# A change to a kernel

A Trainium2 kernel in raw Bass. Each change is traced through the code before it is run; then its result is given, and at the end why.

## The inputs

From the reference program:

~~~python
kernel_name = 'mk_gps_d1_gnn_r16_01db31'
~~~

The reference program's inputs, by name, type and shape:

~~~text
x: float32 [3125, 256]
src: int32 [53125]
dst: int32 [53125]
edge_weight: float32 [53125]
L0_gnn_W: float32 [256, 256]
L0_gnn_b: float32 [256]
L0_mix_Wq: float32 [256, 256]
L0_mix_Wk: float32 [256, 256]
L0_mix_Wv: float32 [256, 256]
L0_mix_Wm: float32 [256, 256]
L0_mix_W1: float32 [512, 512]
L0_mix_W2: float32 [512, 256]
L0_mix_g1: float32 [256]
L0_mix_b1: float32 [256]
L0_mix_g2: float32 [256]
L0_mix_b2: float32 [256]
L0_ffn_gate_w: float32 [256, 16]
L0_ffn_gate_b: float32 [16]
L0_ffn_w1: float32 [16, 256, 512]
L0_ffn_w2: float32 [16, 256, 512]
L0_ffn_w3: float32 [16, 512, 256]
~~~

## The kernel

This version passes the check below. Parts that the changes do not touch are left out, as marked.

~~~python
from contextlib import ExitStack
import concourse.bass as bass
from concourse import mybir
ALU = mybir.AluOpType
ACT = mybir.ActivationFunctionType
F32 = mybir.dt.float32
BF16 = mybir.dt.bfloat16
I32 = mybir.dt.int32
AX = mybir.AxisListType.X
DVE = (mybir.EngineType.DVE,)
PE = (mybir.EngineType.PE,)
SP = (mybir.EngineType.SP,)
P = 128
# ... lines 14 to 17 left out
def gps_layer(nc, x, src, dst, edge_weight, gnn_W, gnn_b, Wq, Wk, Wv, Wm, W1, W2, g1, b1, g2, b2,
              gate_w, gate_b, ew1, ew2, ew3, out):
    N, C = x.shape
# ... lines 21 to 25 left out
    NG = 13
    COLS = -(-E // P)
    GE = COLS // NG
    GT = GE
    LAST_ROW = E - (P - 1) * COLS
    BINS = NT
    CROSS = BINS - 1
    STEPS = GT + CROSS
    FIELDS = 3
# ... lines 35 to 42 stand in the diff
    RING = 4
    UNITS = GT // 2 + PAIRS
    HID = W1.shape[1]
    HC = HID // P
    NE = gate_w.shape[1]
    EH = ew1.shape[2]
    EHC = EH // P
    ETILES = (2 * N + NE * (P - 1)) // P
    HD = C // HEADS
# ... lines 52 to 58 stand in the diff
    with ExitStack() as ctx:
        def sb(name, shape, dt=F32):
            return ctx.enter_context(nc.sbuf_tensor(name, shape, dt))
        def sem(name):
            return ctx.enter_context(nc.semaphore(name))
        xnT = sb("xnT", [P, KC, NT * P])
        agg = sb("agg", [P, NT, C])
        arena = sb("arena", [P, 2 * GT * C])
        rows = [arena[:, h * GT * C:(h + 1) * GT * C].rearrange("p (t c) -> p t c", c=C) for h in range(2)]
        xn = arena[:, 0:NT * C].rearrange("p (t c) -> p t c", c=C)
        ident = sb("ident", [P, P])
        iota = sb("iota", [P, P])
        iota_all = sb("iota_all", [P, NT * P])
        before = sb("before", [P, P])
        after = sb("after", [P, P])
        ones = sb("ones", [P, P])
# ... lines 75 to 92 left out
        slots = sb("slots", [P, 2, NT], I32)
        slot_parts = sb("slot_parts", [P, 2, 2, NT], I32)
        token = sb("token", [P, NT, 2])
        token_tile = sb("token_tile", [P, ETILES])
        token_of = sb("token_of", [P, ETILES], I32)
        spare_row = sb("spare_row", [P, 1])
        gates = sb("gates", [P, 2, NT])
        owner = sb("owner", [1, ETILES], I32)
# ... lines 101 to 105 left out
        edge_i = sb("edge_i", [P, 2, COLS], I32)
        edge = sb("edge", [P, FIELDS, COLS])
        bin_f = edge_i[:, 1, :].bitcast(F32)
        in_bin = sb("in_bin", [P, BINS, GE])
        count = sb("count", [P, 1 + BINS * GE])
        in_tile = sb("in_tile", [P, CH, GT])
        record = [sb(f"record{k}", [P, CH, FIELDS, GT]) for k in range(2)]
        in_slot = [sb(f"in_slot{k}", [P, CH, P]) for k in range(2)]
        place_i = sb("place_i", [P, 3, GE], I32)
        place_f = sb("place_f", [P, GE])
# ... lines 116 to 130 stand in the diff
                at[0] = start
            a = arena[:, at[0]:at[0] + slots_ * width].rearrange("p (s c) -> p s c", c=width)
            at[0] += slots_ * width
            return a
        y_ring = ring(C, 2 * U, GT * C)
        k_neg = ring(C)
        keys_of = ring(C)
        assert at[0] <= 2 * GT * C
# ... lines 139 to 144 left out
        assert at[0] <= 2 * GT * C
# ... lines 146 to 156 left out
        assert e_end + NT * P <= 2 * GT * C
# ... lines 158 to 160 left out
        back_at = sb("back_at", [P, ETILES], I32)
# ... lines 162 to 169 left out
            for s in shape:
                n *= s
            a = arena[:, r_at[0]:r_at[0] + n]
            r_at[0] += n
            if len(shape) == 2:
                a = a.rearrange("p (a b) -> p a b", b=shape[1])
            return a if dt == F32 else a.bitcast(dt)
# ... lines 177 to 184 stand in the diff
        gnn_turned, gnnT_ready = sem("gnn_turned"), sem("gnnT_ready")
        xn_turned, xnT_kept, ky_made, y_kept, k_exp, k_ready = sem("xn_turned"), sem("xnT_kept"), sem("ky_made"), sem("y_kept"), sem("k_exp"), sem("k_ready")
# ... lines 187 to 193 stand in the diff
        ring_att, ring_msg, ring_msgT, ring_msgT_sb = sem("ring_att"), sem("ring_msg"), sem("ring_msgT"), sem("ring_msgT_sb")
        ring_mm, ring_n1, ring_n1T, ring_n1T_sb = sem("ring_mm"), sem("ring_n1"), sem("ring_n1T"), sem("ring_n1T_sb")
        ring_h, ring_h_sb, ring_h2, ring_h2_read = sem("ring_h"), sem("ring_h_sb"), sem("ring_h2"), sem("ring_h2_read")
        ring_x1 = sem("ring_x1")
        ring_n3, n3_stored, ring_n3T, ring_n3T_sb, ring_gate, logits_made = sem("ring_n3"), sem("n3_stored"), sem("ring_n3T"), sem("ring_n3T_sb"), sem("ring_gate"), sem("logits_made")
        ring_var = [sem(f"ring_var{n}") for n in range(3)]
        ring_std = [sem(f"ring_std{n}") for n in range(3)]
        logits_neg, exp_ready, choice_counts, choice_prefix, slots_ready = sem("logits_neg"), sem("exp_ready"), sem("choice_counts"), sem("choice_prefix"), sem("slots_ready")
        etiles_made, row_numbers, tile_numbers = sem("etiles_made"), sem("row_numbers"), sem("tile_numbers")
        places_made, tokens_summed, tokens_ready = sem("places_made"), sem("tokens_summed"), sem("tokens_ready")
        e_weights = [sem(f"e_weights{s}") for s in range(WS)]
        e_rows = [sem(f"e_rows{s}") for s in range(WS)]
        e_turned, e_feat, e_h1, e_h2, e_silu, e_hidden, e_out, e_out_sb = (
            sem("e_turned"), sem("e_feat"), sem("e_h1"), sem("e_h2"), sem("e_silu"), sem("e_hidden"), sem("e_out"), sem("e_out_sb"))
        e_added = sem("e_added")
        x1_stored, gates_made, gates_summed, gates_ready, out_written = sem("x1_stored"), sem("gates_made"), sem("gates_summed"), sem("gates_ready"), sem("out_written")
# ... lines 210 to 213 left out
        def tile_of(a, i, j):
            return a[:].rearrange("p (a b) c -> p a b c", b=U)[:, bass.ds(i, 1), j, :].rearrange("p a c -> p (a c)")
        def xnT_of(k, i, j):
            return xnT[:, k, :].rearrange("p (a b c) -> p a b c", b=U, c=P)[:, bass.ds(i, 1), j, :].rearrange("p a c -> p (a c)")
        def edges_of(a, g, k=None):
            first = g * GE + (0 if k is None else k * CH)
            return a[:, first:first + (GE if k is None else CH)]
        count_begin = count[:, 0:BINS * GE].rearrange("p (b c) -> p b c", c=GE)[:, :, 0]
        count_end = count[:, 1:1 + BINS * GE].rearrange("p (b c) -> p b c", c=GE)[:, :, GE - 1]
        x_tiles = x[0:(NT - 1) * P, :].rearrange("(t p) c -> p t c", p=P)
        def evictions(g, unit):
            return g * EVICTS + (2 * unit + 2 if unit < GT // 2 else GT + unit - GT // 2 + 1)
        def evictions_before(g, unit):
            return evictions(g, unit - RING) if unit >= RING else evictions(g - 1, unit - RING + UNITS)
        def bank_of(g, unit):
            return bank[(g * UNITS + unit) % RING]
        block = ctx.enter_context(nc.Block())
        @block.sync
        def _(sp):
# ... lines 233 to 250 left out
            for a, b in ((bias_row[:, 0, :], b2), (bias_row[:, 1, :], gnn_b)):
                sp.dma_start(a, b.rearrange("(a c) -> a c", a=1).to_broadcast([P, C])).then_inc(biases_loaded, 16)
            loads = [(wq[:, :, :], Wq.rearrange(chunks, p=P)), (wm[:, :, :], Wm.rearrange(chunks, p=P)),
                     (w1[:, :, :], W1.rearrange(chunks, p=P)),
                     (w2[:, :, :], W2.rearrange(chunks, p=P)), (gw[:, :, :], gate_w.rearrange(chunks, p=P)),
                     (g2r[:, :], g2.rearrange("(a c) -> a c", a=1).to_broadcast([P, C])),
                     (gate_row[:, :], gate_b.rearrange("(a c) -> a c", a=1).to_broadcast([P, NE]))]
# ... lines 258 to 288 left out
            def e_owner(q, s):
                return nc.values_load(owner[0:1, :].rearrange("p (a b) -> p a b", b=WS)[:, bass.ds(q, 1), s], engines=SP,
                                   min_val=0, max_val=NE - 1,
                                   skip_runtime_bounds_check_because="it is a minimum with NE - 1 of a count")
            def e_load_weights(e, s, kinds):
                for w, b, k in kinds:
                    sp.dma_start(w[s].rearrange("p (k n) -> p k n", k=k),
                                 b.rearrange("e (k p) n -> e p k n", p=P)[bass.ds(e, 1), :, :, :].rearrange("e p k n -> (e p) k n"))\
# ... lines 297 to 324 left out
        def _(act):
# ... lines 326 to 331 left out
                act.wait_ge(var_ready, i + 1)
                act.activation(x_root[:, 0, own], x_stat[:, own, 7], ACT.Sqrt, bias=epsc[:, 0:1]).then_inc(std_ready, 1)
            def slot_hot(g, k):
                act.wait_ge(places_ready, g + 1)
                if g * CHUNKS + k >= 2:
                    act.wait_ge(reordered, g * CHUNKS + k - 1)
                for c in range(CH):
# ... lines 339 to 344 stand in the diff
                    act.wait_ge(xn_turned, t + 1)
                    act.activation(xnT[:, :, t * P:(t + 1) * P], bank[j][:, 0:C].rearrange("p (k c) -> p k c", k=KC), ACT.Copy)\
                        .then_inc(xnT_kept, 1)
            x_roots(0)
            x_roots(1)
            act.wait_ge(gnn_turned, 1)
            act.activation(wky[:, :, C:2 * C], bank[6][:, :].rearrange("p (k n) -> p k n", k=KC), ACT.Copy).then_inc(gnnT_ready, 1)
            keep_turned(0)
            x_roots(2)
            slot_hot(0, 0)
            slot_hot(0, 1)
            x_roots(3)
            slot_hot(0, 2)
            x_roots(4)
            slot_hot(0, 3)
            for i in range(TURNS):
                for j in range(U):
                    t = i * U + j
                    act.wait_ge(ky_made, t + 1)
                    if i >= 1:
                        act.wait_ge(k_ready, t - U + 1)
                    act.activation(k_neg[:, j, :], bank[j][:, 0:C], ACT.Relu, scale=-1.0)
                    if i >= 2 and j == 0:
                        act.wait_ge(y_stored[i % 2], 16 * (i // 2))
                    act.activation(y_ring[:, (i % 2) * U + j, :], bank[j][:, C:2 * C], ACT.Copy).then_inc(y_kept, 1)
                    act.drain()
# ... lines 371 to 383 stand in the diff
                act.wait_ge(ring_qneg, ready(i * U + j))
                act.nop(nofuse=True)
                act.activation(neg[:, j, :], neg[:, j, :], ACT.Exp).then_inc(ring_qexp, 1)
            def copy_out(i, j, produced, b, to, done):
                act.wait_ge(produced, ready(i * U + j))
                act.nop(nofuse=True)
                act.activation(to, bank[b][:, 0:C], ACT.Copy).then_inc(done, 1)
# ... lines 391 to 396 left out
            def n1_turned(i, j):
                act.wait_ge(ring_n1T, ready(i * U + j))
                act.nop(nofuse=True)
                for k in range(KC):
                    last = act.activation(feat[:, j, k * P:(k + 1) * P], bank[j][:, k * P:(k + 1) * P], ACT.Identity,
                                          scale=g1c[:, k:k + 1], bias=b1c[:, k:k + 1])
# ... lines 403 to 407 left out
            def dense(i, past):
# ... lines 409 to 418 left out
                for j in range(U):
# ... lines 420 to 422 left out
                    if past is not None:
# ... lines 424 to 439 left out
            for c in range(2):
                act.wait_ge(etiles_made, c + 1)
                act.activation(numbered[:, c, :, 0, :], in_etile[:, c, :, :], ACT.Copy, scale=token[:, 0, 0:1]).then_inc(row_numbers, 1)
# ... lines 443 to 451 left out
        def _(pool):
# ... lines 453 to 455 left out
            pool.memset(agg[:, NT - 1, :], 0.0)
            pool.drain().then_inc(zero_pad, 1)
            pool.memset(epsc[:, :], LN_EPS)
            pool.memset(ones[:, :], 1.0)
            pool.memset(ident[:, :], 0.0)
            pool.memset(before[:, :], 1.0)
            pool.memset(after[:, :], 1.0)
# ... lines 463 to 471 stand in the diff
            pool.affine_select(out=before[:, :], in_=before[:, :], compare_op=ALU.is_gt, fill=0.0, base=0,
                               pattern=[[1, P]], channel_multiplier=-1)
            pool.affine_select(out=after[:, :], in_=after[:, :], compare_op=ALU.is_gt, fill=0.0, base=0,
                               pattern=[[-1, P]], channel_multiplier=1)
# ... lines 476 to 481 stand in the diff
            pool.iota(token[:, :, 0], [[0, NT]], base=0, channel_multiplier=1, allow_small_or_imprecise_dtypes=True)
            pool.iota(token[:, :, 1], [[1, NT]], base=1, channel_multiplier=0, allow_small_or_imprecise_dtypes=True)
            pool.iota(spare_row[:, :], [[0, 1]], base=N + P, channel_multiplier=1, allow_small_or_imprecise_dtypes=True)
            pool.wait_ge(biases_loaded, 32)
            pool.tensor_tensor(bias_row[:, 0, :], bias_row[:, 0, :], bias_row[:, 1, :], ALU.add)
            for i in range(TURNS):
                own = slice(i * U, (i + 1) * U)
                pool.wait_ge(xn_ready, i + 1)
                pool.tensor_tensor(agg[:, own, :], agg[:, own, :], xn[:, own, :], ALU.add)
                pool.drain()
                pool.tensor_tensor(agg[:, own, :], agg[:, own, :], bias_row[:, 0, :].unsqueeze(1).to_broadcast([P, U, C]), ALU.add)
            pool.drain().then_inc(base_ready, 1)
            def gather(g):
                h = g % 2
                pool.wait_ge(list_ready, g + 1)
                if g >= 2:
                    pool.wait_ge(met, (g - 1) * STEPS)
                for t in range(GT):
                    pool.indirect_dma_start(rows[h][:, t, :], None, y_rows,
                                            bass.IndirectOffsetOnAxis(ap=gather_i[h][:, t:t + 1], axis=0)).then_inc(gathered[h][t // GC], 16)
# ... lines 502 to 504 left out
            for g in range(NG):
                gather(g)
            for c in range(2):
                pool.wait_ge(etiles_made, c + 1)
                pool.tensor_tensor(numbered[:, c, :, 1, :], in_etile[:, c, :, :],
                                   token[:, :, 1].unsqueeze(2).to_broadcast([P, NT, ETILES]), ALU.mult).then_inc(tile_numbers, 1)
            def e_gather(n):
                pool.indirect_dma_start(e_x[:, n % WS, :], None, n3_rows, bass.IndirectOffsetOnAxis(ap=token_of[:, n:n + 1], axis=0))\
                    .then_inc(e_rows[n % WS], 16)
            def e_add(n):
# ... lines 515 to 517 left out
                pool.indirect_dma_start(sum_rows, bass.IndirectOffsetOnAxis(ap=back_at[:, n:n + 1], axis=0), e_y[:, n % 2, :], None,
                                        compute_op=ALU.add).then_inc(e_added, 16)
# ... lines 520 to 531 left out
        def _(pe):
# ... lines 533 to 536 left out
            def turn(j, a, b=None):
                for k in range(KC):
                    last = pe.transpose(bank[j if b is None else b][:, k * P:(k + 1) * P], a[:, j, k * P:(k + 1) * P], ident[:, :])
                return last
            def project(j, w, n):
                for k in range(KC):
                    last = pe.matmul(bank[j][:, 0:n], feat[:, j, k * P:(k + 1) * P], w[:, k, 0:n],
                                     start=(k == 0), stop=(k == KC - 1))
                return last
            pe.wait_ge(consts_ready, 1)
# ... lines 547 to 556 stand in the diff
                pe.wait_ge(slot_hot_ready, g * CHUNKS + k + 1)
                if k == 0:
                    pe.matmul(bins_of_tiles, ones[0:BINS, :], meets[:, :], start=True, stop=True)
                for c in range(CH):
# ... lines 561 to 566 stand in the diff
                    t = i * U + j
                    if i >= 1:
                        pe.wait_ge(k_ready, t - U + 1)
                        pe.wait_ge(y_kept, t - U + 1)
                    for k in range(KC):
                        last = pe.transpose(bank[j][:, k * P:(k + 1) * P], xn[:, t, k * P:(k + 1) * P], ident[:, :])
                    last.then_inc(xn_turned, 1)
            def project_ky(i):
# ... lines 575 to 580 left out
            def sum_xk(i):
                for j in range(U):
# ... lines 583 to 588 left out
                    for m in range(KC):
                        last = pe.matmul(bank[6][:, m:m + 1], keys_of[0:tokens, j, m * P:(m + 1) * P], ones[0:tokens, 0:1],
# ... lines 591 to 594 left out
            for m in range(KC):
                for k in range(KC):
                    last = pe.transpose(bank[6][:, k * C + m * P:k * C + (m + 1) * P], gnn_raw[:, m, k * P:(k + 1) * P], ident[:, :])
            last.then_inc(gnn_turned, 1)
            turn_xn(0)
            pe.wait_ge(gnnT_ready, 1)
            for i in range(TURNS):
                project_ky(i)
                if i == 0:
# ... lines 604 to 609 stand in the diff
                sum_xk(i)
                if i >= 1:
                    reorder(1, i - 1)
            pe.wait_ge(xk_ready, 1)
            for m in range(KC):
                for k in range(KC):
                    last = pe.matmul(bank[6][:, (m + 1) * P:(m + 2) * P], XK[:, k, m * P:(m + 1) * P], wv[:, k, m * P:(m + 1) * P],
                                     start=(k == 0), stop=(k == KC - 1))
            last.then_inc(kv_made, 1)
            def add_up(g):
                h = g % 2
                pe.wait_ge(list_ready, g + 1)
# ... lines 622 to 634 stand in the diff
                _, row_of = nc.values_load_multi_w_load_instructions(
                    cross_row[h][0:1, :], engines=PE, min_val=0, max_val=GT - 1,
                    skip_runtime_bounds_check_because="tiles are clipped when the list is made")
# ... lines 638 to 647 stand in the diff
                        reorder(g + 2, (b + 6) // 8)
            for g in range(NG):
                add_up(g)
            pe.wait_ge(weights_loaded, 16 * 11)
            pe.wait_ge(evicted, NG * EVICTS)
            pe.wait_ge(kvd_ready, 1)
            def query(i, j):
# ... lines 655 to 708 left out
            def dense(i, past):
                for j in range(U):
                    query(i, j)
                if past is not None:
# ... lines 713 to 721 left out
                for j in range(U):
# ... lines 723 to 725 left out
                    if past is not None:
# ... lines 727 to 739 left out
            pe.matmul(bank[7][:, 32:32 + NE], ones[:, :], tiny[:, 0, 0:NE], start=True, stop=True).then_inc(choice_prefix, 1)
# ... lines 741 to 757 left out
            def e_turn(n, q, s):
# ... lines 759 to 762 left out
                for k in range(KC):
                    last = pe.transpose(bank[4 + h][:, k * P:(k + 1) * P], e_x[:, s, k * P:(k + 1) * P], ident[:, :])
# ... lines 765 to 802 left out
        def _(dve):
# ... lines 804 to 816 left out
            def x_norm(i):
# ... lines 818 to 821 left out
                for t in range(i * U, (i + 1) * U):
                    last = dve.tensor_scalar(xn[:, t, :], agg[:, t, :], x_stat[:, t, 6:7], x_root[:, 1, t:t + 1],
                                             ALU.subtract, ALU.mult)
                last.then_inc(xn_ready, 1)
            def count_bins(g):
                dve.tensor_tensor(in_bin[:, :, :], edges_of(bin_f, g).unsqueeze(1).to_broadcast([P, BINS, GE]),
                                  iota[:, 0:BINS].unsqueeze(2).to_broadcast([P, BINS, GE]), ALU.is_equal)
                dve.drain()
                flat = in_bin[:, :, :].rearrange("p b c -> p (b c)")
                dve.tensor_tensor_scan(count[:, 1:1 + BINS * GE], flat, flat, 0.0, ALU.add, ALU.max).then_inc(counts_ready, 1)
            def find_places(g):
                dve.wait_ge(prefix_ready, g + 1)
                places = count[:, 1:1 + BINS * GE].rearrange("p (b c) -> p b c", c=GE)
                dve.scalar_tensor_tensor(places, cross_before.unsqueeze(2).to_broadcast([P, BINS, GE]), -1.0, places,
                                         ALU.add, ALU.add)
                dve.tensor_copy(ends[:, :], ends_col)
                dve.drain()
                dve.tensor_tensor(places, places, in_bin[:, :, :], ALU.mult)
                dve.tensor_scalar(meets[:, :], tile_start[:, :], ends[:, 0:1], None, ALU.is_ge)
                dve.drain()
                with nc.allow_low_precision(reason="each sum is one whole number and zeros"):
                    dve.tensor_reduce(place_i[:, 0, :], places.rearrange("p b c -> p c b"), AX, ALU.add)
# ... lines 844 to 847 left out
                dve.tensor_scalar(place_f[:, :], place_i[:, 2, :], -1.0, None, ALU.mult).then_inc(places_ready, 1)
            def make_records(g, k):
                own = slice(k * CH, (k + 1) * CH)
                dve.drain()
                dve.tensor_tensor(in_tile[:, :, :], place_i[:, 1, own].unsqueeze(2).to_broadcast([P, CH, GT]),
                                  iota[:, 0:GT].unsqueeze(1).to_broadcast([P, CH, GT]), ALU.is_equal)
                dve.drain()
                if g * CHUNKS + k >= 2:
                    dve.wait_ge(reordered, g * CHUNKS + k - 1)
                for f in range(FIELDS):
                    last = dve.tensor_tensor(record[k % 2][:, :, f, :], in_tile[:, :, :],
                                             edges_of(edge[:, f, :], g, k).unsqueeze(2).to_broadcast([P, CH, GT]), ALU.mult)
                last.then_inc(record_ready, 1)
            def make_list(g):
                h = g % 2
                field = [in_order[:, f * GT:(f + 1) * GT] for f in range(FIELDS)]
                dve.wait_ge(reordered, (g + 1) * CHUNKS)
                dve.drain()
                dve.tensor_copy(gather_i[h][:, :], field[1])
                dve.tensor_copy(node[h][:, 0:GT], field[0])
                dve.tensor_copy(weight[h][:, 0:GT], field[2])
# ... lines 869 to 883 stand in the diff
                    dve.wait_ge(k_exp, t + 1)
                    if i >= 1:
                        dve.wait_ge(xk_added, t - U + 1)
                    dve.scalar_tensor_tensor(keys_of[:, j, :], bank[j][:, 0:C], 0.0, k_neg[:, j, :], ALU.max, ALU.add).then_inc(k_ready, 1)
            x_stats(0)
            dve.wait_ge(edges_loaded, 96)
            dve.tensor_copy(edge[:, 0, :], edge_i[:, 0, :])
# ... lines 891 to 906 left out
            x_norm(2)
            make_records(0, 2)
            x_stats(4)
            x_norm(3)
            make_records(0, 3)
            x_norm(4)
            keys(0)
# ... lines 914 to 919 stand in the diff
            make_records(1, 1)
            make_records(1, 2)
            keys(3)
# ... lines 923 to 936 stand in the diff
                dve.wait_ge(evicted, g * EVICTS + t)
                dve.tensor_tensor(own, bank_of(g, t // 2)[:, (t % 2) * C:(t % 2 + 1) * C], own, ALU.add).then_inc(evicted, 1)
            def evict_pair(g, a):
                own = agg[:, 2 * a + 1:2 * a + 3, :].rearrange("p t c -> p (t c)")
                dve.wait_ge(met, g * STEPS + GT + 2 * a + 2)
                dve.wait_ge(evicted, g * EVICTS + GT + a)
                dve.tensor_tensor(own, bank_of(g, GT // 2 + a), own, ALU.add).then_inc(evicted, 1)
# ... lines 944 to 979 stand in the diff
                    make_list(g + 2)
            dve.wait_ge(base_ready, 1)
            for g in range(NG):
                add_up(g)
                if g == 0:
                    dve.wait_ge(kv_made, 1)
                    for m in range(KC):
                        dve.tensor_scalar(KV[:, m, 0:P], bank[6][:, (m + 1) * P:(m + 2) * P], 1.0 / N, None, ALU.mult)
# ... lines 988 to 995 left out
            def queries(i):
                for j in range(U + 2):
# ... lines 998 to 1001 left out
                    if j >= 2:
# ... lines 1003 to 1005 left out
                        dve.scalar_tensor_tensor(wide[:, t, 0:C], bank[t][:, 0:C], 0.0, neg[:, t, :], ALU.max, ALU.add).then_inc(ring_qelu, 1)
            def messages(i):
                for j in range(U + 2):
                    if j >= 2:
                        t = j - 2
                        both = bank[t][:, 0:KC * (P + HPC)].rearrange("p (m c) -> p m c", m=KC)
                        for m in range(KC):
                            last = dve.scalar_tensor_tensor(
                                tok[:, t, m * P:(m + 1) * P].rearrange("p (a d) -> p a d", a=HPC),
                                both[:, m, 0:P].rearrange("p (a d) -> p a d", a=HPC), float(N),
                                tiny[:, 1, (t % 2) * KC * HPC + m * HPC:(t % 2) * KC * HPC + (m + 1) * HPC].unsqueeze(2)
                                .to_broadcast([P, HPC, HD]), ALU.mult, ALU.mult)
# ... lines 1018 to 1022 left out
                    if j < U:
# ... lines 1024 to 1027 left out
                        dve.tensor_scalar(z, both[:, :, P:P + HPC], ATT_EPS, None, ALU.add)
                    dve.drain()
            def layer_norm(n, i, produced, source, result):
                for j in range(U + 2):
                    if j < U:
                        if produced is not None:
# ... lines 1034 to 1046 left out
            def plain(n, source, to, done, wait=None):
                def result(j):
                    t = j - 1
                    if 0 <= t < U:
                        if wait is not None:
                            wait(t)
                        dve.tensor_scalar(to[:, t, :], source(t), stat[:, n, t, 6:7], stat[:, n, t, 9:10], ALU.subtract, ALU.mult)\
                            .then_inc(done, 1)
                return result
            def residual(i):
                def result(j):
                    if 1 <= j < U + 1:
                        t = j - 1
                        dve.scalar_tensor_tensor(tok[:, t, :], bank[t][:, 0:C], stat[:, 1, t, 6:7], g2r[:, :], ALU.subtract, ALU.mult)\
                            .then_inc(ring_h2_read, 1)
                    if j >= 2:
                        t = j - 2
                        dve.scalar_tensor_tensor(tile_of(agg, i, t), tok[:, t, :], stat[:, 1, t, 9:10], tile_of(agg, i, t), ALU.mult, ALU.add)\
                            .then_inc(ring_x1, 1)
                return result
            def last_norm_and_gate(i):
# ... lines 1068 to 1075 left out
                dve.tensor_tensor(logits[:, :, :].rearrange("p (a b) e -> p a b e", b=U)[:, bass.ds(i, 1), :, :]
                                  .rearrange("p a b e -> p (a b) e"),
                                  bank[7][:, 0:U * NE].rearrange("p (b e) -> p b e", b=U),
                                  gate_row[:, :].unsqueeze(1).to_broadcast([P, U, NE]), ALU.add).then_inc(logits_made, 1)
            def dense(i, past):
# ... lines 1081 to 1084 left out
                if past is not None:
# ... lines 1086 to 1097 left out
            iota_e = iota[:, 0:NE].unsqueeze(1).to_broadcast([P, NT, NE])
            def wide_of(a):
                return a.unsqueeze(2).to_broadcast([P, NT, NE])
# ... lines 1101 to 1104 left out
            dve.tensor_reduce(total, logits[:, :, :], AX, ALU.add)
# ... lines 1106 to 1108 left out
            dve.tensor_tensor(logits[:, :, :], logits[:, :, :], wide_of(total), ALU.mult)
            dve.drain()
            for c, chosen in ((0, hot1), (1, hot2)):
# ... lines 1112 to 1115 left out
                dve.scalar_tensor_tensor(cand, cand, float(NE), iota_e, ALU.mult, ALU.add)
# ... lines 1117 to 1119 left out
                dve.tensor_tensor(chosen, iota_e, wide_of(pick), ALU.is_equal)
                dve.drain()
                if c == 0:
                    dve.scalar_tensor_tensor(logits[:, :, :], hot1, -2.0, logits[:, :, :], ALU.mult, ALU.add)
                    dve.drain()
            dve.tensor_tensor(total, gates[:, 0, :], gates[:, 1, :], ALU.add)
# ... lines 1126 to 1128 left out
            for c in range(2):
                dve.tensor_tensor(gates[:, c, :], gates[:, c, :], total, ALU.mult)
# ... lines 1131 to 1141 left out
            dve.tensor_tensor(cand, hot1, hot2, ALU.add)
            dve.drain()
            dve.tensor_tensor(taken, cand.rearrange(by_expert), valid[:, :].unsqueeze(1).to_broadcast([P, NE, NT]), ALU.mult)
# ... lines 1145 to 1147 left out
            dve.tensor_tensor_scan(run[:, 1:1 + NE * NT], flat, flat, 0.0, ALU.add, ALU.max)
# ... lines 1149 to 1153 left out
            tiles_i = routing(NE, dt=I32)
            dve.tensor_scalar(tiles_i, bank[7][:, 32:32 + NE], float(P - 1), None, ALU.add)
# ... lines 1156 to 1160 left out
            dve.tensor_tensor_scan(tiny[:, 2, 0:NE], tiny[:, 1, 0:NE], tiny[:, 1, 0:NE], 0.0, ALU.add, ALU.max)
# ... lines 1162 to 1164 left out
            dve.scalar_tensor_tensor(tiny[:, 3, 0:NE], tiny[:, 3, 0:NE], float(P), begin, ALU.mult, ALU.subtract)
            dve.drain()
            dve.tensor_tensor(tiny[:, 3, 0:NE], bank[7][:, 0:NE], tiny[:, 3, 0:NE], ALU.add)
            dve.drain()
            spot = run[:, 0:NE * NT].rearrange("p (e t) -> p e t", t=NT)
            dve.tensor_tensor(spot, spot, tiny[:, 3, 0:NE].unsqueeze(2).to_broadcast([P, NE, NT]), ALU.add)
            dve.drain()
            for c, chosen in ((0, hot1), (1, hot2)):
                dve.tensor_tensor(taken, spot, chosen.rearrange(by_expert), ALU.mult)
                dve.drain()
                dve.tensor_reduce(first, taken.rearrange("p e t -> p t e"), AX, ALU.add)
# ... lines 1176 to 1179 left out
            dve.tensor_tensor(over[0:1], tiny[0:1, 2, 0:NE].unsqueeze(1).to_broadcast([1, ETILES, NE]),
                              iota[0:1, 0:ETILES].unsqueeze(2).to_broadcast([1, ETILES, NE]), ALU.is_le)
            dve.drain()
            last_of = routing(ETILES)
            dve.tensor_reduce(last_of[0:1], over[0:1], AX, ALU.add)
            dve.drain()
            dve.tensor_scalar(last_of[0:1], last_of[0:1], float(NE - 1), None, ALU.min)
# ... lines 1187 to 1192 left out
            for part, to, n, done in ((1, in_etile, ETILES, etiles_made), (0, in_place, P, places_made)):
                for c in range(2):
                    dve.tensor_tensor(to[:, c, :, :], slot_parts[:, part, c, :].unsqueeze(2).to_broadcast([P, NT, n]),
                                      iota[:, 0:n].unsqueeze(1).to_broadcast([P, NT, n]), ALU.is_equal).then_inc(done, 1)
            def gated_slots(c):
                for n in range(3):
                    dve.tensor_tensor(gated[:, c, :, n, :], in_etile[:, c, :, :],
                                      gate_piece[:, c, n, :].unsqueeze(2).to_broadcast([P, NT, ETILES]), ALU.mult).then_inc(gates_made, 1)
# ... lines 1201 to 1204 left out
            dve.tensor_scalar(token_tile[:, :], bank[6][:, ETILES:2 * ETILES], -1.0, None, ALU.add)
            dve.drain()
            dve.scalar_tensor_tensor(token_tile[:, :], token_tile[:, :], float(P), bank[6][:, 0:ETILES], ALU.mult, ALU.add)
# ... lines 1208 to 1213 left out
            dve.scalar_tensor_tensor(back_at[:, :], unused[:, :], spare_row[:, 0:1], token_tile[:, :], ALU.mult, ALU.add)
# ... lines 1215 to 1217 left out
            for n in (1, 0):
                dve.drain()
                dve.tensor_tensor(slot_gate[:, :], summed[:, n, :], slot_gate[:, :], ALU.add)
# ... lines 1221 to 1226 left out
            def e_gated(n, h):
# ... lines 1228 to 1231 left out
                dve.tensor_tensor(e_hid[:, h, :], bank[2 + h][:, :], e_act[:, h, :], ALU.mult).then_inc(e_hidden, 1)
            def e_result(n, n_half, h):
                dve.wait_ge(e_out, n + 3)
                if n_half is not None:
                    dve.wait_ge(e_added, 32 * n_half + 16 * h - 16)
                dve.nop(nofuse=True)
                gate_of = (slot_gate[:, n:n + 1] if isinstance(n, int) else
                           slot_gate[:, :].rearrange("p (a b) -> p a b", b=2)[:, bass.ds(n_half, 1), h])
                dve.tensor_scalar(e_y[:, h, :], bank[6 + h][:, 0:C], gate_of, None, ALU.mult).then_inc(e_out_sb, 1)
# ... lines 1241 to 1276 left out
~~~

## The check

Each version is built for the chip and then run in the instruction-level simulator with its race detector on. The run must end, and the outputs must be finite and agree with the reference within bounds. A version can fail by a data race, a semaphore race, a deadlock, NaN or inf, wrong values, a read of memory that it has not written, or a refusal by the build. The simulator fills memory that was never written with NaN and refuses most reads of bytes that still belong to an earlier tile.

## Change 1, to the kernel above

~~~diff
--- before.py
+++ after.py
@@ -35,8 +35,9 @@
     CH = 8
     CHUNKS = GE // CH
     GC = 4
-    HOTS = 8
-    LEAD = 4
+    HB = 8
+    ROW_BATCHES = GT // HB
+    BATCHES = STEPS // HB
     MLOAD = 16
     PAIRS = CROSS // 2
     EVICTS = GT + PAIRS
@@ -52,7 +53,7 @@
     HPC = P // HD
     WS = 4
     assert NT == U * TURNS and GE * NG == COLS and 0 < LAST_ROW <= COLS and ETILES % WS == 0
-    assert GE % CH == 0 and GT % GC == 0 and GT % MLOAD == 0 and CROSS % 2 == 0 and CROSS <= 32
+    assert GE % CH == 0 and GT % GC == 0 and GT % HB == 0 and CROSS % HB == 0 and GT % MLOAD == 0 and CROSS % 2 == 0 and CROSS <= 32
     y_rows = nc.dram_tensor("y_rows", [N, C], F32).ap()
     n3_rows = nc.dram_tensor("n3_rows", [N, C], F32).ap()
     sum_rows = nc.dram_tensor("sum_rows", [N + P, C], F32).ap()
@@ -116,15 +117,18 @@
         ends = sb("ends", [BINS, 1])
         tile_start = sb("tile_start", [BINS, GT])
         meets = sb("meets", [BINS, GT])
-        start_i = sb("start_i", [1, 3, CROSS], I32)
+        start_i = sb("start_i", [GT, 4, CROSS], I32)
+        tile_no = sb("tile_no", [GT, 1])
+        nodeT = sb("nodeT", [GT, P])
+        met_first = sb("met_first", [GT, CROSS])
+        cross_node = [sb(f"cross_node{h}", [P, CROSS]) for h in range(2)]
         bin_of = [sb(f"bin_of{h}", [1, GT], I32) for h in range(2)]
         cross_row = [sb(f"cross_row{h}", [1, CROSS], I32) for h in range(2)]
-        cross_col = [sb(f"cross_col{h}", [1, CROSS], I32) for h in range(2)]
         gather_i = [sb(f"gather_i{h}", [P, GT], I32) for h in range(2)]
-        node = [sb(f"node{h}", [P, GT + 1]) for h in range(2)]
-        weight = [sb(f"weight{h}", [P, GT + 1]) for h in range(2)]
+        node = [sb(f"node{h}", [P, GT]) for h in range(2)]
+        weight = [sb(f"weight{h}", [P, GT]) for h in range(2)]
         node_in_bin = [sb(f"node_in_bin{h}", [P, GT]) for h in range(2)]
-        hot = sb("hot", [P, HOTS, P])
+        hot = sb("hot", [P, 2, HB, P])
         at = [0]
         def ring(width, slots_=U, start=None):
             if start is not None:
@@ -177,8 +181,9 @@
         psum = ctx.enter_context(nc.psum_tensor("psum", [P, 8 * 512], F32))
         bank = [psum[:, i * 512:(i + 1) * 512] for i in range(8)]
         cross_before, ends_col, ends_row, bins_of_tiles, in_order = (
-            bank[7][:, 0:BINS], bank[7][0:BINS, 32:33], bank[7][0:1, 40:40 + BINS], bank[7][:, 72:72 + GT],
+            bank[7][:, 0:BINS], bank[7][0:BINS, 32:33], bank[7][0:GT, 40:40 + BINS], bank[7][:, 72:72 + GT],
             bank[7][:, 128:128 + FIELDS * GT])
+        turned_nodes, picked_nodes = bank[7][0:GT, 256:256 + P], bank[7][:, 384:384 + CROSS]
         edges_padded, edges_loaded, weights_loaded, first_weights, zero_pad = sem("edges_padded"), sem("edges_loaded"), sem("weights_loaded"), sem("first_weights"), sem("zero_pad")
         consts_ready, var_ready, std_ready, xn_ready, y_stored = sem("consts_ready"), sem("var_ready"), sem("std_ready"), sem("xn_ready"), [sem(f"y_stored{h}") for h in range(2)]
         x_loaded = [sem(f"x_loaded{i}") for i in range(TURNS)]
@@ -187,7 +192,9 @@
         xk_added, xk_ready, kv_made, kvd_ready = sem("xk_added"), sem("xk_ready"), sem("kv_made"), sem("kvd_ready")
         base_ready, biases_loaded = sem("base_ready"), sem("biases_loaded")
         counts_ready, prefix_ready, record_ready, reordered, list_ready = sem("counts_ready"), sem("prefix_ready"), sem("record_ready"), sem("reordered"), sem("list_ready")
-        hot_ready, met, evicted = sem("hot_ready"), sem("met"), sem("evicted")
+        hot_ready, met, evicted, rows_scaled = sem("hot_ready"), sem("met"), sem("evicted"), sem("rows_scaled")
+        nodes_kept, nodes_turned, nodeT_kept, nodes_picked, picks_kept = (
+            sem("nodes_kept"), sem("nodes_turned"), sem("nodeT_kept"), sem("nodes_picked"), sem("picks_kept"))
         gathered = [[sem(f"gathered{h}_{q}") for q in range(GT // GC)] for h in range(2)]
         places_ready, slot_hot_ready = sem("places_ready"), sem("slot_hot_ready")
         ring_q, ring_qneg, ring_qexp, ring_qelu = sem("ring_q"), sem("ring_qneg"), sem("ring_qexp"), sem("ring_qelu")
@@ -339,6 +346,15 @@
                     act.activation(in_slot[k % 2][:, c, :], iota[:, :], ACT.Abs, bias=place_f[:, k * CH + c:k * CH + c + 1])
                 act.drain()
                 act.activation(in_slot[k % 2][:, :, :], in_slot[k % 2][:, :, :], ACT.Relu, scale=-1.0, bias=1.0).then_inc(slot_hot_ready, 1)
+            def scale_rows(g, q):
+                h = g % 2
+                act.wait_ge(gathered[h][q], 16 * GC * (g // 2 + 1))
+                for t in range(q * GC, (q + 1) * GC):
+                    last = act.activation(rows[h][:, t, :], rows[h][:, t, :], ACT.Copy, scale=weight[h][:, t:t + 1])
+                last.then_inc(rows_scaled, 1)
+            def keep_nodes(g):
+                act.wait_ge(nodes_turned, g + 1)
+                act.activation(nodeT[:, :], turned_nodes, ACT.Copy).then_inc(nodeT_kept, 1)
             def keep_turned(i):
                 for j in range(U):
                     t = i * U + j
@@ -371,13 +387,21 @@
                     act.activation(k_neg[:, j, :], k_neg[:, j, :], ACT.Exp, scale=-1.0).then_inc(k_exp, 1)
                 if i + 1 < TURNS:
                     keep_turned(i + 1)
+                if i == 1:
+                    keep_nodes(0)
                 if i >= 1:
                     slot_hot(1, i - 1)
             act.wait_ge(xk_added, NT)
             act.activation(XK[:, :, :], bank[5][:, :].rearrange("p (k c) -> p k c", k=KC), ACT.Copy).then_inc(xk_ready, 1)
-            for g in range(2, NG):
-                for k in range(CHUNKS):
-                    slot_hot(g, k)
+            for q in range(GT // GC):
+                scale_rows(0, q)
+            for g in range(NG - 1):
+                scale_rows(g + 1, 0)
+                keep_nodes(g + 1)
+                for q in range(1, GT // GC):
+                    scale_rows(g + 1, q)
+                    if g + 2 < NG and q in (2, 3, 4, 6):
+                        slot_hot(g + 2, (2, 3, 4, 6).index(q))
             act.wait_ge(weights_loaded, 16 * 11)
             act.wait_ge(evicted, NG * EVICTS)
             def q_exp(i, j):
@@ -463,9 +487,6 @@
             pool.memset(valid[:, :], 1.0)
             pool.memset(KVd[:, :, :], 0.0)
             pool.memset(count[:, 0:1], 0.0)
-            for h in range(2):
-                pool.memset(node[h][:, GT:GT + 1], 0.0)
-                pool.memset(weight[h][:, GT:GT + 1], 0.0)
             pool.drain()
             pool.affine_select(out=ident[:, :], in_=ident[:, :], compare_op=ALU.not_equal, fill=1.0, base=0,
                                pattern=[[-1, P]], channel_multiplier=1)
@@ -476,6 +497,7 @@
             pool.affine_select(out=valid[:, NT - 1:NT], in_=valid[:, NT - 1:NT], compare_op=ALU.is_gt, fill=0.0, base=LAST,
                                pattern=[[0, 1]], channel_multiplier=-1)
             pool.iota(iota[:, :], [[1, P]], base=0, channel_multiplier=0, allow_small_or_imprecise_dtypes=True)
+            pool.iota(tile_no[:, :], [[0, 1]], base=0, channel_multiplier=1, allow_small_or_imprecise_dtypes=True)
             pool.iota(tile_start[:, :], [[P, GT]], base=0, channel_multiplier=0, allow_small_or_imprecise_dtypes=True)
             pool.drain().then_inc(consts_ready, 1)
             pool.iota(iota_all[:, :], [[1, NT * P]], base=0, channel_multiplier=0, allow_small_or_imprecise_dtypes=True)
@@ -547,10 +569,10 @@
             def prefix(g):
                 pe.wait_ge(counts_ready, g + 1)
                 if g >= 1:
-                    pe.wait_ge(list_ready, g)
+                    pe.wait_ge(picks_kept, g)
                 pe.matmul(cross_before, before[:, :], count_end, start=True, stop=False)
                 pe.matmul(cross_before, after[:, :], count_begin, start=False, stop=True)
-                pe.matmul(ends_row, ones[:, 0:1], count_end, start=True, stop=True)
+                pe.matmul(ends_row, ones[:, 0:GT], count_end, start=True, stop=True)
                 pe.matmul(ends_col, count_end, ones[:, 0:1], start=True, stop=True).then_inc(prefix_ready, 1)
             def reorder(g, k):
                 pe.wait_ge(record_ready, g * CHUNKS + k + 1)
@@ -561,6 +583,13 @@
                     last = pe.matmul(in_order, in_slot[k % 2][:, c, :], record[k % 2][:, c, :, :].rearrange("p f t -> p (f t)"),
                                      start=(k == 0 and c == 0), stop=(k == CHUNKS - 1 and c == CH - 1))
                 last.then_inc(reordered, 1)
+            def turn_nodes(g):
+                pe.wait_ge(nodes_kept, g + 1)
+                pe.transpose(turned_nodes, node[g % 2][:, :], ident[:, :]).then_inc(nodes_turned, 1)
+            def pick_nodes(g):
+                pe.wait_ge(nodeT_kept, g + 1)
+                pe.wait_ge(list_ready, g + 1)
+                pe.matmul(picked_nodes, nodeT[:, :], met_first[:, :], start=True, stop=True).then_inc(nodes_picked, 1)
             def turn_xn(i):
                 pe.wait_ge(xn_ready, i + 1)
                 for j in range(U):
@@ -604,6 +633,8 @@
                     for k in range(CHUNKS):
                         reorder(0, k)
                 if i == 1:
+                    turn_nodes(0)
+                    pick_nodes(0)
                     prefix(1)
                 if i + 1 < TURNS:
                     turn_xn(i + 1)
@@ -622,13 +653,18 @@
                 for t in range(GT):
                     n = g * STEPS + t
                     if t % GC == 0:
-                        pe.wait_ge(gathered[h][t // GC], 16 * GC * (g // 2 + 1))
-                    pe.wait_ge(hot_ready, n + 1)
+                        pe.wait_ge(rows_scaled, (g * GT + t) // GC + 1)
+                    if t % HB == 0:
+                        pe.wait_ge(hot_ready, n // HB + 1)
                     if t % 2 == 0 and g * UNITS + t // 2 >= RING:
                         pe.wait_ge(evicted, evictions_before(g, t // 2))
-                    pe.matmul(bank_of(g, t // 2)[:, (t % 2) * C:(t % 2 + 1) * C], hot[:, n % HOTS, :], rows[h][:, t, :],
+                    pe.matmul(bank_of(g, t // 2)[:, (t % 2) * C:(t % 2 + 1) * C], hot[:, n // HB % 2, n % HB, :], rows[h][:, t, :],
                               start=True, stop=True).then_inc(met, 1)
-                    if g + 2 < NG and t == 12:
+                    if g + 1 < NG and t == 6:
+                        turn_nodes(g + 1)
+                    if g + 1 < NG and t == 9:
+                        pick_nodes(g + 1)
+                    if g + 2 < NG and t == 14:
                         prefix(g + 2)
                     if g + 2 < NG and t == 28:
                         reorder(g + 2, 0)
@@ -638,10 +674,11 @@
                 for b in range(CROSS):
                     n = g * STEPS + GT + b
                     unit = GT // 2 + b // 2
-                    pe.wait_ge(hot_ready, n + 1)
+                    if n % HB == 0:
+                        pe.wait_ge(hot_ready, n // HB + 1)
                     if b % 2 == 0:
                         pe.wait_ge(evicted, evictions_before(g, unit))
-                    pe.matmul(bank_of(g, unit)[:, (b % 2) * C:(b % 2 + 1) * C], hot[:, n % HOTS, :],
+                    pe.matmul(bank_of(g, unit)[:, (b % 2) * C:(b % 2 + 1) * C], hot[:, n // HB % 2, n % HB, :],
                               rows[h][:, bass.ds(row_of[b], 1), :].rearrange("p t c -> p (t c)"),
                               start=True, stop=True).then_inc(met, 1)
                     if g + 2 < NG and b in (2, 10, 18):
@@ -869,15 +906,21 @@
                 dve.tensor_copy(bin_of[h][:, :], bins_of_tiles[0:1, :])
                 dve.tensor_copy(start_i[:, 0, :], ends_row[:, 0:CROSS])
                 dve.drain()
-                dve.scalar_tensor_tensor(node_in_bin[h][:, :], bins_of_tiles, -float(P), node[h][:, 0:GT], ALU.mult, ALU.add)
+                dve.scalar_tensor_tensor(node_in_bin[h][:, :], bins_of_tiles, -float(P), node[h][:, 0:GT], ALU.mult, ALU.add)\
+                    .then_inc(nodes_kept, 1)
                 dve.tensor_scalar(start_i[:, 1, :], start_i[:, 0, :], 7, None, ALU.arith_shift_right)
                 dve.tensor_scalar(start_i[:, 2, :], start_i[:, 0, :], P - 1, None, ALU.bitwise_and)
                 dve.drain()
                 dve.tensor_scalar(start_i[:, 2, :], start_i[:, 2, :], 0.0, float(GT), ALU.is_equal, ALU.mult)
-                dve.tensor_scalar(cross_row[h][:, :], start_i[:, 1, :], float(GT - 1), None, ALU.min)
-                dve.drain()
-                dve.tensor_tensor(cross_col[h][:, :], start_i[:, 1, :], start_i[:, 2, :], ALU.max)
+                dve.tensor_scalar(cross_row[h][:, :], start_i[0:1, 1, :], float(GT - 1), None, ALU.min)
+                dve.drain()
+                dve.tensor_tensor(start_i[:, 3, :], start_i[:, 1, :], start_i[:, 2, :], ALU.max)
+                dve.drain()
+                dve.tensor_scalar(met_first[:, :], start_i[:, 3, :], tile_no[:, 0:1], None, ALU.is_equal)
                 dve.drain().then_inc(list_ready, 1)
+            def keep_picked(g):
+                dve.wait_ge(nodes_picked, g + 1)
+                dve.tensor_copy(cross_node[g % 2][:, :], picked_nodes).then_inc(picks_kept, 1)
             def keys(i):
                 for j in range(U):
                     t = i * U + j
@@ -914,6 +957,7 @@
             make_list(0)
             count_bins(1)
             keys(1)
+            keep_picked(0)
             find_places(1)
             make_records(1, 0)
             keys(2)
@@ -923,14 +967,21 @@
             make_records(1, 3)
             keys(4)
             make_list(1)
-            def hot_row(g, t):
-                n = g * STEPS + t
-                dve.tensor_scalar(hot[:, n % HOTS, :], iota[:, :], node_in_bin[g % 2][:, t:t + 1], weight[g % 2][:, t:t + 1],
-                                  ALU.is_equal, ALU.mult).then_inc(hot_ready, 1)
-            def hot_cross(g, b, col):
-                n = g * STEPS + GT + b
-                dve.tensor_scalar(hot[:, n % HOTS, :], iota_all[:, (b + 1) * P:(b + 2) * P], node[g % 2][:, bass.ds(col, 1)],
-                                  weight[g % 2][:, bass.ds(col, 1)], ALU.is_equal, ALU.mult).then_inc(hot_ready, 1)
+            def hot_batch(g, j):
+                to = hot[:, (g * BATCHES + j) % 2, :, :]
+                if j < ROW_BATCHES:
+                    made = dve.tensor_tensor(to, node_in_bin[g % 2][:, j * HB:(j + 1) * HB].unsqueeze(2).to_broadcast([P, HB, P]),
+                                             iota[:, :].unsqueeze(1).to_broadcast([P, HB, P]), ALU.is_equal)
+                else:
+                    b = (j - ROW_BATCHES) * HB
+                    made = dve.tensor_tensor(to, cross_node[g % 2][:, b:b + HB].unsqueeze(2).to_broadcast([P, HB, P]),
+                                             iota_all[:, (b + 1) * P:(b + 1 + HB) * P].rearrange("p (b c) -> p b c", c=P), ALU.is_equal)
+                made.then_inc(hot_ready, 1)
+            def next_batch(g, j):
+                if j < BATCHES:
+                    hot_batch(g, j)
+                elif g + 1 < NG:
+                    hot_batch(g + 1, j - BATCHES)
             def evict_row(g, t, its_bin):
                 own = agg[:, bass.ds(its_bin, 1), :].rearrange("p t c -> p (t c)")
                 dve.wait_ge(met, g * STEPS + (t | 1) + 1)
@@ -944,36 +995,30 @@
             def add_up(g):
                 h = g % 2
                 if g == 0:
-                    for t in range(LEAD):
-                        hot_row(g, t)
+                    hot_batch(0, 0)
+                    hot_batch(0, 1)
                 for t in range(GT):
                     if t % MLOAD == 0:
                         _, its_bin = nc.values_load_multi_w_load_instructions(
                             bin_of[h][0:1, t:t + MLOAD], engines=DVE, min_val=0, max_val=BINS - 1,
                             skip_runtime_bounds_check_because="a tile's first edge lies in a bin")
-                    if t == GT - LEAD:
-                        _, col_of = nc.values_load_multi_w_load_instructions(
-                            cross_col[h][0:1, :], engines=DVE, min_val=0, max_val=GT,
-                            skip_runtime_bounds_check_because="tiles are clipped when the list is made")
-                    if t + LEAD < GT:
-                        hot_row(g, t + LEAD)
-                    else:
-                        hot_cross(g, t + LEAD - GT, col_of[t + LEAD - GT])
                     evict_row(g, t, its_bin[t % MLOAD])
+                    if t % HB == HB - 1:
+                        next_batch(g, t // HB + 2)
+                    if g + 1 < NG and t == 10:
+                        keep_picked(g + 1)
                     if g + 2 < NG:
                         if t == 2:
                             count_bins(g + 2)
-                        if t == 16:
+                        if t == 17:
                             find_places(g + 2)
                         if t in (22, 26):
                             make_records(g + 2, (t - 22) // 4)
                 for b in range(CROSS):
-                    if b + LEAD < CROSS:
-                        hot_cross(g, b + LEAD, col_of[b + LEAD])
-                    elif g + 1 < NG:
-                        hot_row(g + 1, b + LEAD - CROSS)
                     if b % 2 == 1:
                         evict_pair(g, b // 2)
+                    if b % HB == HB - 1:
+                        next_batch(g, ROW_BATCHES + b // HB + 2)
                     if g + 2 < NG and b in (3, 11):
                         make_records(g + 2, 2 + b // 8)
                 if g + 2 < NG:
~~~

### Trace

1. Hunks in order.
 - Constants: `HB=8`, `ROW_BATCHES=GT//HB`, `BATCHES=STEPS//HB` replace `HOTS` and `LEAD`; the assert gains two terms.
 - SBUF: `start_i` becomes [GT,4,CROSS]; `tile_no`, `nodeT`, `met_first`, `cross_node` are new; `cross_col` goes; `node` and `weight` lose column GT; `hot` becomes [P,2,HB,P].
 - PSUM bank 7: `ends_row` takes GT partitions; `turned_nodes` is at columns 256–383, `picked_nodes` from 384.
 - Semaphores: `rows_scaled`, `nodes_kept`, `nodes_turned`, `nodeT_kept`, `nodes_picked`, `picks_kept`.
 - ACT: `scale_rows`, `keep_nodes`, their calls, and `slot_hot(g+2, ..)` spread among them.
 - Pool: two memsets removed, `tile_no` iota added.
 - PE: `prefix` waits on `picks_kept`; `turn_nodes` and `pick_nodes` are added; `add_up` waits on `rows_scaled` and on batches.
 - DVE: `make_list` builds `met_first`; `keep_picked`, `hot_batch`, `next_batch`; `add_up` reordered.

2. Sizes. `(2, 3, 4, 6).index(q)` gives four chunks, and `CH = 8`, so GE = GT = 32. `keys(4)` and `x_norm(4)` show five turns, so TURNS is at least 5. The banks and the 24 crossings that fit `b in (2, 10, 18)` suggest U = 5, NT = 25, CROSS = 24, STEPS = 56, BATCHES = 7. The assert `CROSS % HB == 0` holds for 24.

3. Bank 7 accumulation. Could a new `start=True` write clear the bits of `in_order` in mid-group? The Trainium skill states that such a matmul clears the whole bank's bits over the quadrants it writes. Within `add_up(g)` the order is turn at t=6, pick at t=9, prefix at t=14, `reorder(g+2, 0)` at t=28, then chunks 1 to 3 at b=2, 10, 18. Nothing new falls between t=28 and b=18. Before the loop, `turn_nodes(0)` and `pick_nodes(0)` come after all four `reorder(0, k)` and before `reorder(1, 0)`. The groups stay whole.

4. Bank 7 collisions. Does ACT's read of `turned_nodes` meet a DVE read or PE write? DVE's last bank read in `make_list` is the `scalar_tensor_tensor` that increments `nodes_kept`, and `turn_nodes` waits for it. ACT reads after `nodes_turned`; the next PE write to bank 7 is `pick_nodes`, behind `pe.wait_ge(nodeT_kept, g + 1)`. DVE's next bank 7 read is `keep_picked`, behind `nodes_picked`. Then `prefix` waits `picks_kept`. One chain orders all of it.

5. Values. `met_first[t,b]` is 1 where the start tile equals t. An aligned or past-the-end start becomes 32 and matches no `tile_no` in 0..31, so the picked node is 0. `iota_all[:, (b + 1) * P:...]` begins at 128, so node 0 makes a zero row. `tile_no` is written before the drain that raises `consts_ready`. `start_i` is filled on 32 partitions because `ends_row` now uses `ones[:, 0:GT]`. The arithmetic agrees with the old `cross_col`.

6. `hot` slots. Batch 2 is written after `evict_row(0, 7)`, which waits `met >= 8`, so steps 0..7 have been read. Batch 6 follows `evict_pair(g, 3)`, waiting met at 40 within the group; its slot was batch 4, steps 32..39. At b=23 `next_batch(g, 8)` makes batch 1 of the next group after met 56. No overwrite is early.

7. In-place scaling. `scale_rows` waits for the gather, which itself waited on `list_ready`, so `weight[h]` is written. PE reads after `rows_scaled`, `(g*32+t)//4+1`, which counts one increment per quarter in order. `make_list(g+2)` rewrites `weight[h]` after all `met` of g. `ACT.Copy` with a [P,1] scale already appears in the `numbered` line.

8. Pre-loop waits, PE side. What does PE do at turn i=1? In order: `project_ky(1)`, `turn_nodes(0)`, `pick_nodes(0)`, `prefix(1)`, then `turn_xn(2)`. `turn_nodes(0)` needs `nodes_kept >= 1`, given by `make_list(0)`, which precedes `keys(1)` on DVE. `pick_nodes(0)` opens with `pe.wait_ge(nodeT_kept, 1)`. The first `nodeT_kept` increment is in `keep_nodes(0)` on ACT.

9. Pre-loop waits, ACT side. At i=1, after the Exp activations, the code reads `if i + 1 < TURNS:` `keep_turned(i + 1)`, and only then `if i == 1:` `keep_nodes(0)`. So `keep_turned(2)` comes first. Its opening wait is `act.wait_ge(xn_turned, t + 1)` with t = 2·U, which is 11 for U = 5.

10. Who raises `xn_turned` to 11? Each tile gives one increment, in `turn_xn`. `turn_xn(0)` before the loop gives 5 and `turn_xn(1)` at i=0 gives 10. The eleventh needs `turn_xn(2)`, which PE issues after `pick_nodes(0)`. PE is held there by `nodeT_kept`; ACT, whose queue the Trainium skill calls strict FIFO, is held in `keep_turned(2)` before `keep_nodes(0)`. The two wait on each other: PE on ACT's `keep_nodes(0)`, ACT on PE's `turn_xn(2)`.

11. Could something break the cycle? The unshown lines of `project_ky` and `sum_xk` precede or follow this point; the printed `turn_xn` calls leave turn 2 nowhere else, since `turn_xn(i + 1)` covers each turn once. Another increment of `nodeT_kept` would have to come from `keep_nodes(g + 1)`, which stands after the whole turn loop. The cycle depends on no timing: at 10 increments against a wait for 11, every schedule ends there. DVE then stops too, in `keep_picked(0)`, which waits on `nodes_picked`.

12. Remaining places. In the main loop ACT runs `scale_rows(g+1, 0)` before `keep_nodes(g + 1)`; the quarter it waits for comes from `gather(g+1)`. For g ≥ 1 that needs `met` of g−1 complete, which earlier PE work gives. `keep_nodes(1)` follows PE's t=6, whose rows were all scaled earlier. `slot_hot(g+2, 0)` at q=2 needs `find_places(g+2)` at DVE t=17, fed by prefix at t=14; nothing there waits on a later quarter of ACT. No second cycle shows.

13. Space. `hot` grows 4 KiB per partition, with small additions near 1 KiB; many allocations are left out, so the total cannot be formed. The removed memsets served only column GT, which no line now reads.

14. Weighing. The dataflow, bank order and slot reuse trace clean, and space is an unprovable lesser risk. The certain fault is the circular wait in the pre-loop at turn 1, between `pick_nodes(0)` ahead of `turn_xn(2)` on PE and `keep_turned(2)` ahead of `keep_nodes(0)` on ACT. The forecast is a deadlock before the first message-passing group begins.

Verdict before the run: it deadlocks (chance of passing: 4 in 100).

### Result

The version deadlocked.

~~~text
DeadlockException: Deadlock detected!
simulate(): machine quiescent with 14 timeline(s) still parked — deadlock:
  Core 0: ACT waits for PE, PE waits for ACT.
  The program has branches, so an instruction said to be still to come may never run.
  Core 0: ACT is stuck at I-399 (Activation, kernel.py:362): xn_turned (Sem118) is 10 and must be >= 11. PE I-4042 (Matmult, kernel.py:601) would add 1, but comes 9 instructions after I-4030, where PE is stuck; 14 more instructions would add to it.
  Core 0: PE is stuck at I-4030 (EventSemaphore
~~~

## Trying a fix

Steps 8 to 10 found this fault. ACT waits in `keep_turned(2)` for `xn_turned` at 11 with 10 counted; PE I-4042, which would add the eleventh, stands behind I-4030, likely `pick_nodes(0)`'s wait, though the message is cut there. `keep_nodes(0)` must precede `keep_turned(2)`.

~~~diff
--- before.py
+++ after.py
@@ -386,8 +386,8 @@
                     act.drain()
                     act.activation(k_neg[:, j, :], k_neg[:, j, :], ACT.Exp, scale=-1.0).then_inc(k_exp, 1)
+                if i == 1:
+                    keep_nodes(0)
                 if i + 1 < TURNS:
                     keep_turned(i + 1)
-                if i == 1:
-                    keep_nodes(0)
                 if i >= 1:
                     slot_hot(1, i - 1)
~~~

`keep_nodes(0)` now needs only `turn_nodes(0)`, which follows `project_ky(1)` and `make_list(0)`. By then ACT has issued turn 1's Exp work, so `keys(1)` and `keep_picked(0)` can finish, `prefix(1)` passes and `turn_xn(2)` feeds `keep_turned(2)`. The build already reached simulation, so space is settled. The main loop has not yet run; a race there, or in left-out guards on the arena, is the remaining risk, but its printed waits form no cycle. Chance of passing: 82 in 100.

The patched version passed the check.

The run confirms that the cycle is gone and that the whole version passes in the simulator; the patched version was not run on a chip. The pass after moving only `keep_nodes(0)` also bears out that PE was held by the wait for `nodeT_kept`, which the cut message does not name. The move cures the fault and adds no needless order: `turn_xn(2)` already stood behind `pick_nodes(0)` on PE, so `keep_turned(2)` could not finish before `keep_nodes(0)`. The other place, both node calls after `turn_xn(i + 1)` on PE, was not tried; `prefix(1)` would have to move behind them too, since it waits for `picks_kept`, which follows from `pick_nodes(0)`.

## Why change 1 failed

The deciding rule comes from the code: each engine's program order against the semaphore counts. Before the change PE's turn 1 held only `prefix(1)` between `project_ky(1)` and `turn_xn(2)`, and the waits of `prefix(1)`, `counts_ready` and `list_ready`, come from DVE. A chip should hang too: the Trainium skill's page on debugging hangs lists unsatisfiable semaphore waits as a cause, and its PSUM page calls ScalarE's queue strict FIFO (not run on a chip).

The trace in hindsight. The forecast was right, and by the reported cause. Steps 8 to 10 decided it, and they hold. Steps 7 and 12 misname one thing: the chunk of `GC = 4` tiles that they call a quarter is an eighth, since with GT = 32 `GT // GC` is 8. Step 2 inferred U = 5 and NT = 25 from lines partly left out; the message supports both, since 10 increments plus the one at I-4042 plus 14 more make 25. Step 13 left space open; the version was built and simulated, which settles that doubt. Step 12's finding of no second cycle in the main loop is borne out for the simulator by the patched version, which differs only in the place of `keep_nodes(0)`. The trace named no second fault, and the run showed none.

To carry over. When a change inserts a two-engine handshake into an existing software-pipelined loop, write out both engines' programs for that turn in order. Check that neither engine waits for an increment that the other gives only behind a wait for something the first engine gives later, directly or through a third engine.
